# A change to a kernel

A Trainium2 kernel in raw Bass. Each change is traced through the code before it is run; then its result is given, and at the end why.

## The inputs

From the reference program:

~~~python
kernel_name = 'mk_adaln_d2_jaxref_r8_079e14'
~~~

The reference program's inputs, by name, type and shape:

~~~text
L0_attn_x: float32 [16, 512, 128]
L0_attn_A: float32 [128, 16, 16]
L0_attn_Bp: float32 [128, 16]
L0_attn_Cp: float32 [128, 16]
L0_attn_Dp: float32 [128]
L0_attn_Wg: float32 [128, 128]
L0_attn_bg: float32 [128]
L0_attn_gamma: float32 [128]
L0_attn_beta: float32 [128]
L0_ffn_gate_w: float32 [128, 8]
L0_ffn_gate_b: float32 [8]
L0_ffn_expert_w: float32 [8, 128, 128]
L0_ffn_expert_b: float32 [8, 128]
L0_c: float32 [16, 128]
L0_wmod: float32 [128, 768]
L1_attn_Wq: float32 [128, 128]
L1_attn_bq: float32 [128]
L1_attn_Wk: float32 [128, 128]
L1_attn_bk: float32 [128]
L1_attn_Wv: float32 [128, 128]
L1_attn_bv: float32 [128]
L1_attn_Wo: float32 [128, 128]
L1_attn_bo: float32 [128]
L1_ffn_norm_scale: float32 [128]
L1_ffn_gate_w: float32 [128, 8]
L1_ffn_gate_b: float32 [8]
L1_ffn_mlp1_w: float32 [8, 128, 512]
L1_ffn_mlp1_b: float32 [8, 512]
L1_ffn_mlp2_w: float32 [8, 256, 128]
L1_ffn_mlp2_b: float32 [8, 128]
L1_c: float32 [16, 128]
L1_wmod: float32 [128, 768]
~~~

## The kernel

This version passes the check below. Parts that the changes do not touch are left out, as marked.

~~~python
from contextlib import ExitStack
import concourse.bass as bass
from concourse import mybir
from concourse.alu_op_type import AluOpType as ALU
F32 = mybir.dt.float32
BF16 = mybir.dt.bfloat16
I32 = mybir.dt.int32
U32 = mybir.dt.uint32
ACT = mybir.ActivationFunctionType
AX = mybir.AxisListType
P = 128
D = 128
C = 4
N = 16
R = 8
# ... lines 16 to 18 left out
E = 8
I2 = 512
U = 4
EPS = 1e-5
# ... lines 23 to 28 left out
ROWS = ("ga_gamma", "ga_beta", "cb1", "sb1", "gb1")
def build(nc, a, out):
    B = a["x"].shape[0]
    NI = B // U
    TILES = B * C
    rows_dram = nc.dram_tensor("rows_dram", [B, len(ROWS) * D], F32).ap()
    taps_dram = nc.dram_tensor("taps_dram", [D, 2 * P], F32)
    ctx = ExitStack()
    names_used = []
    with ctx:
        def sb(name, shape, dt=F32, scope=ctx):
            names_used.append(name)
            return scope.enter_context(nc.sbuf_tensor(f"{name}_{len(names_used)}", shape, dt))
        phase_sems = []
        passed = nc.alloc_semaphore(name="passed")
        def sem(name):
            phase_sems.append(nc.alloc_semaphore(name=name))
            return phase_sems[-1]
        def hold(eng, semaphore, value, i=None):
            eng.wait_ge(semaphore, value)
            eng.sem_inc(passed, 1)
        def wait(eng, semaphore, value):
            eng.wait_ge(semaphore, value)
# ... lines 52 to 58 left out
        def k(name, parts=P):
            at, width = CON[name]
            return con[0:parts, at:at + width]
        ident = k("ident")
        def ps3(j):
            return ps[:, 3 * j:3 * j + 3, :].rearrange("p k n -> p (k n)")
        x_tok = sb("x_tok", [P, TILES, D])
# ... lines 66 to 71 stand in the diff
        toep = [sb(f"toep{u}", [P, R, P], scope=ssm) for u in range(U)]
        wg = sb("wg", [P, D], scope=ssm)
        bg = sb("bg", [P, 1], scope=ssm)
        with ExitStack() as sc:
# ... lines 76 to 125 left out
            s_rows = sem("s_rows")
# ... lines 127 to 161 left out
            with nc.Block() as block:
                @block.sync
                def _(sp):
# ... lines 165 to 171 left out
                    def load(b):
                        sp.dma_start(x_tok[:, b * C:(b + 1) * C, :], a["x"][b].rearrange("(c p) d -> p c d", p=P)).then_inc(s_x[b // U], 16)
# ... lines 174 to 178 left out
                    for j, name in enumerate(("gamma", "beta")):
                        sp.dma_start(vecs[:, j, :], a[name].partition_broadcast(B)).then_inc(s_par, 16)
# ... lines 181 to 187 left out
                    sp.wait_ge(s_rows, 1)
                    sp.dma_start(rows_dram, rowv[:, :, :].rearrange("b j d -> b (j d)")).then_inc(s_rout, 16)
# ... lines 190 to 198 left out
                def _(pool):
                    nc.gpsimd.memset(cbd[:, :, :], 0.0).then_inc(s_zero, 1)
                    nc.gpsimd.memset(dcol[:, :], 0.0).then_inc(s_zero, 1)
                    nc.gpsimd.memset(taps[:, :, 0:P], 0.0).then_inc(s_zero, 1)
                    nc.gpsimd.memset(states_of[:, :, CARRY, :], 0.0).then_inc(s_zero, 1)
                    def roots(i):
                        ts = slice(i * NT1, (i + 1) * NT1)
                        pool.wait_ge(s_mv, i + 1)
                        nc.gpsimd.tensor_scalar(rstd[:, ts], mv[:, ts, 1], EPS, None, ALU.add).then_inc(s_ve, 1)
                        pool.wait_ge(s_ve, i + 1)
                        nc.gpsimd.tensor_tensor(rstd[:, ts], rstd[:, ts], k("minus_half"), ALU.pow).then_inc(s_rs, 1)
                    pool.wait_ge(s_con, 16)
                    for i in range(NI):
                        roots(i)
                @block.vector
                def _(dve):
                    seen = [0]
                    def statistics(many):
                        for t in range(seen[0], seen[0] + many):
                            if t % NT1 == 0:
                                dve.wait_ge(s_x[t // NT1], 16 * U)
                            last = nc.vector.bn_stats(st[:, t, :], x_tok[:, t, :])
                        last.then_inc(s_st, many)
                        dve.wait_ge(s_st, seen[0] + many)
                        for t in range(seen[0], seen[0] + many):
                            last = nc.vector.bn_aggr(mv[:, t, :], st[:, t, :])
                            if t % NT1 == NT1 - 1:
                                last.then_inc(s_mv, 1)
                        seen[0] += many
# ... lines 228 to 249 left out
                    def gate_step(n):
# ... lines 251 to 271 left out
                        if n == 4:
                            nc.vector.tensor_scalar(mod_t[:, GA_BO, :], mod_t[:, GA1, :], bo[:, :], None, ALU.mult)
                            nc.vector.tensor_tensor(rowv[:, 0, :], ga0[:, :], vecs[:, 0, :], ALU.mult)
                            nc.vector.tensor_tensor(rowv[:, 1, :], ga0[:, :], vecs[:, 1, :], ALU.mult).then_inc(s_rows, 1)
# ... lines 276 to 287 left out
                    for lv in range(LEVELS):
                        m = 1 << lv
                        for q in range(FOURS):
# ... lines 291 to 303 left out
                            if slot == 17:
                                dve.wait_ge(s_zero, 1)
                                nc.vector.tensor_tensor(cbd[:, :, 0:R], ccol[:, :].unsqueeze(2).to_broadcast([P, G, R]),
                                                        k("group_of").unsqueeze(1).to_broadcast([P, G, R]), ALU.mult).then_inc(s_cbd, 1)
# ... lines 308 to 337 left out
                def _(act):
# ... lines 339 to 403 left out
                def _(pe):
# ... lines 405 to 496 left out
        with ExitStack() as sc:
# ... lines 498 to 509 left out
            s_c1 = [sem(f"p2_carry_product{j}") for j in range(2)]
            s_c2 = [sem(f"p2_carried{j}") for j in range(2)]
            s_cb = sem("p2_carry_spread")
# ... lines 513 to 518 stand in the diff
                      carried0=s_c2[0], carried1=s_c2[1], spread=s_cb, out_ps=s_y, kept=s_yc)
            class Group:
                def __init__(self, eng, i):
                    self.eng, self.i, self.made = eng, i, {}
                def value(self, per, k):
                    if isinstance(self.i, int):
                        return self.i * per + k
                    if (per, k) not in self.made:
                        self.made[per, k] = self.eng.snap(self.i * per + k)
# ... lines 528 to 530 left out
                def done(self, name, v):
                    if self.exists(v):
                        self.eng.wait_ge(s2[name], self.value(U, v + 1))
                def channels(self, v, first=0, many=R):
                    at = (self.i * U + v) * R + first
                    return xg[:, at:at + many, :] if isinstance(self.i, int) else xg[:, bass.ds(at, many), :]
            def groups(eng, body, back=0):
                for i in range(G // U):
# ... lines 539 to 546 stand in the diff
                            src = bass.AP(taps_dram, (g.i * U + v) * (R * 2 * P) + 1, [[1, P], [2 * P, R], [1, P]])
                            sp.dma_start(toep[v][:, :, :], src).then_inc(s_toep[v], 16)
                    groups(sp, body)
                    for u in range(U):
                        sp.wait_ge(s_toep[u], 16 * (G // U - 1))
                @block.scalar
                def _(act):
                    def body(g, steps):
                        for v in steps:
                            if g.exists(v - 4):
                                g.done("out_ps", v - 4)
                                nc.scalar.activation(g.channels(v - 4), ps[:, 4 + v % U, 0:R * TS].rearrange("p (r t) -> p r t", r=R), ACT.Copy).then_inc(s_yc, 1)
                    groups(act, body, back=4)
                @block.vector
                def _(dve):
# ... lines 562 to 566 left out
                    def body(g, steps):
                        for v in steps:
# ... lines 569 to 580 left out
                            if g.exists(v - 2):
# ... lines 582 to 584 left out
                                for c in range(1, C):
                                    src = by_chunk(ends[u][:, :], c - 1)
# ... lines 587 to 593 left out
                def _(pe):
# ... lines 595 to 625 left out
                                                                g.channels(v - 3, r, 1), start=False, stop=(r == R - 1))
                                last.then_inc(s_y, 1)
# ... lines 628 to 638 stand in the diff
            ebf = sb("ebf", [K3, D], scope=sc)
            ebr = sb("ebr", [K3, D], scope=sc)
            ebh = sb("ebh", [K3, D], BF16, scope=sc)
            ebx = sb("ebx", [K3, D], BF16, scope=sc)
# ... lines 643 to 649 stand in the diff
            xn = [sb(f"xn{w}", [P, C, D], scope=sc) for w in range(2)]
            f_t = [sb(f"f_t{w}", [P, C * P], scope=sc) for w in range(W)]
# ... lines 652 to 656 left out
            top = sb("top", [P, C, 8], scope=sc)
            idx = sb("idx", [P, C, 8], U32, scope=sc)
# ... lines 659 to 664 stand in the diff
            down = sb("down", [P, E], scope=sc)
            hot = sb("hot", [P, C, K3], scope=sc)
            TURN, BACK, LOGIT, HOT = 2, 3, 4, 5
            names = ("weights", "split", "y_mean", "x_mean", "mean2", "y_sum", "y_sq", "y_ve", "y_rs", "y_shift", "y_normed", "gamma", "beta", "joined",
                     "x_sum", "x_sq", "x_ve", "x_rs", "x_shift", "normed", "turned", "feat", "lg_ps", "equal", "down", "lg", "max", "idx", "idf", "hot",
                     "hot_ps", "hot_b", "masked", "product", "moe_t", "moe_ps", "added", "sum2", "sq2", "ve2", "rs2", "shift2")
            s = {nm: sem(f"moe_{nm}") for nm in names}
            s_rows = [sem(f"moe_rows{w}") for w in range(W)]
# ... lines 673 to 675 left out
            def tiles(ap, w):
                return ap[:, w * C:(w + 1) * C]
# ... lines 678 to 681 left out
            def done(eng, name, w):
                if exists(w):
                    eng.wait_ge(s[name], w + 1)
# ... lines 685 to 690 stand in the diff
                    eng.wait_ge(s[name], w * E + e + 1)
            with nc.Block() as block:
                @block.sync
                def _(sp):
# ... lines 695 to 702 stand in the diff
                        sp.dma_start(ebf[j * E:(j + 1) * E, :], a["eb0"]).then_inc(s["weights"], 16)
                    sp.dma_start(ew0[:, :, :], a["ew0"]).then_inc(s["weights"], 16)
# ... lines 705 to 711 stand in the diff
                        landed(sp, s_wide, w - W)
                        sp.dma_start(hot_dram[w % W], hot_b[w % W][0:E, :]).then_inc(s_kept[w % W], 16)
                    def spread(w):
                        expert(sp, "masked", w - W, E - 1)
                        landed(sp, s_kept, w)
                        sp.dma_start(wide[w % W][:, :, :], hot_dram[w % W].partition_broadcast(P)).then_inc(s_wide[w % W], 16)
                    load_ahead(0)
                    load_ahead(1)
                    for w in range(B):
                        load_ahead(w + 2)
# ... lines 722 to 728 stand in the diff
                    def means(w, summed, total, shift, mean):
                        if exists(w):
                            done(pool, summed, w)
                            nc.gpsimd.tensor_scalar(tiles(shift, w), tiles(total, w), 1.0 / D, None, ALU.mult).then_inc(s[mean], 1)
                    def scales(w, found, squares, rs, shift, mean, ve, made, shifted):
                        if exists(w):
                            done(pool, found, w)
                            nc.gpsimd.tensor_scalar(tiles(rs, w), tiles(squares, w), 1.0 / D ** 3, EPS, ALU.mult, ALU.add).then_inc(s[ve], 1)
                            done(pool, ve, w)
                            nc.gpsimd.tensor_tensor(tiles(rs, w), tiles(rs, w), k("minus_half")[:, 0:C], ALU.pow).then_inc(s[made], 1)
                            done(pool, made, w)
                            done(pool, mean, w)
                            nc.gpsimd.tensor_tensor(tiles(shift, w), tiles(shift, w), tiles(rs, w), ALU.mult).then_inc(s[shifted], 1)
                    def moments_mean(w):
                        done(pool, "y_sq", w)
                        nc.gpsimd.tensor_scalar(tiles(shift_y, w), moments[:, w * C:(w + 1) * C, 0], -1.0, None, ALU.mult).then_inc(s["y_mean"], 1)
                    def moments_scale(w):
                        done(pool, "y_sq", w)
                        nc.gpsimd.tensor_scalar(tiles(rs_y, w), moments[:, w * C:(w + 1) * C, 1], 1.0, EPS, ALU.mult, ALU.add).then_inc(s["y_ve"], 1)
                        done(pool, "y_ve", w)
                        nc.gpsimd.tensor_tensor(tiles(rs_y, w), tiles(rs_y, w), k("minus_half")[:, 0:C], ALU.pow).then_inc(s["y_rs"], 1)
# ... lines 750 to 755 stand in the diff
                        means(w, "x_sum", sum_x, shift_x, "x_mean")
                    def mean_2(w):
                        means(w, "sum2", sum_2, shift2, "mean2")
                    def scale_y(w):
                        scales(w, "y_sq", sq_y, rs_y, shift_y, "y_mean", "y_ve", "y_rs", "y_shift")
                    def scale_x(w):
                        scales(w, "x_sq", sq_x, rs_x, shift_x, "x_mean", "x_ve", "x_rs", "x_shift")
                    def scale_2(w):
# ... lines 764 to 773 stand in the diff
                    mean_y(10); scale_y(10); mean_2(2); scale_2(2); beta(10); mean_x(9); scale_x(9); mean_y(11); scale_y(11); mean_2(3)
                    scale_2(3); beta(11); mean_x(10); scale_x(10); mean_y(12); scale_y(12); mean_2(4); scale_2(4); beta(12); mean_x(11)
                    scale_x(11); mean_y(13); scale_y(13); mean_2(5); scale_2(5); beta(13); mean_x(12); scale_x(12); mean_y(14)
                    scale_y(14); mean_2(6); scale_2(6); beta(14); mean_x(13); scale_x(13); mean_y(15); scale_y(15); mean_2(7); scale_2(7)
                    beta(15); mean_x(14); scale_x(14); mean_2(8); scale_2(8); mean_x(15); scale_x(15); mean_2(9); scale_2(9); mean_2(10)
                    mean_2(11); mean_2(12); scale_2(10); scale_2(11); scale_2(12); mean_2(13); mean_2(14); scale_2(13); scale_2(14)
                    mean_2(15); scale_2(15)
                @block.scalar
                def _(act):
# ... lines 783 to 791 left out
                    def norm_y(w):
                        if exists(w):
                            done(act, "y_shift", w)
                            done(act, "joined", w - 2)
                            for c in range(C):
                                t = w * C + c
                                last = nc.scalar.activation(yn[w % 2][:, c, :], features_of(t), ACT.Identity, bias=shift_y[:, t:t + 1],
                                                            scale=rs_y[:, t:t + 1])
                            last.then_inc(s["y_normed"], 1)
                    def norm_x(w):
                        if exists(w):
                            done(act, "x_shift", w)
                            done(act, "turned", w - 2)
                            for c in range(C):
                                t = w * C + c
                                last = nc.scalar.activation(xn[w % 2][:, c, :], x_tok[:, t, :], ACT.Identity, bias=shift_x[:, t:t + 1],
                                                            scale=rs_x[:, t:t + 1])
                            last.then_inc(s["normed"], 1)
                    def feat(w):
                        if exists(w):
                            done(act, "turned", w)
                            expert(act, "masked", w - W, E - 1)
                            nc.scalar.activation(f_t[w % W][:, :], ps[:, TURN, :], ACT.Identity, bias=mod_t[:, SB0, w:w + 1],
                                                 scale=mod_t[:, CB0, w:w + 1]).then_inc(s["feat"], 1)
                    def hot_half(w):
                        if exists(w):
                            done(act, "hot_ps", w)
                            landed(act, s_kept, w - W)
                            nc.scalar.activation(hot_b[w % W][:, :], ps[0:K3, HOT, :], ACT.Copy).then_inc(s["hot_b"], 1)
# ... lines 821 to 825 left out
                    def squares_y(w):
                        squares(w, "y_sum", sum_y, sq_y, features_of, "y_sq", 0)
                    def squares_x(w):
# ... lines 829 to 836 stand in the diff
                    squares_x(8); scaled(3); feat(7); squares_y(10); norm_x(8); squares_2(2); norm_y(10); hot_half(6); squares_x(9)
                    scaled(4); feat(8); squares_y(11); norm_x(9); squares_2(3); norm_y(11); hot_half(7); squares_x(10); scaled(5); feat(9)
                    squares_y(12); norm_x(10); squares_2(4); norm_y(12); hot_half(8); squares_x(11); scaled(6); feat(10); squares_y(13)
                    norm_x(11); squares_2(5); norm_y(13); hot_half(9); squares_x(12); scaled(7); feat(11); squares_y(14); norm_x(12)
                    squares_2(6); norm_y(14); hot_half(10); squares_x(13); scaled(8); feat(12); squares_y(15); norm_x(13); squares_2(7)
                    norm_y(15); hot_half(11); squares_x(14); scaled(9); feat(13); norm_x(14); squares_2(8); hot_half(12); squares_x(15)
                    scaled(10); feat(14); norm_x(15); hot_half(13); squares_2(9); scaled(11); feat(15); hot_half(14); squares_2(10)
                    squares_2(11); hot_half(15); scaled(12); scaled(13); squares_2(12); scaled(14); squares_2(13); scaled(15)
                    squares_2(14); squares_2(15)
                @block.vector
                def _(dve):
                    def statistics(w):
                        for c in range(C):
                            last = nc.vector.bn_stats(halves[:, c, :], features_of(w * C + c))
                        last.then_inc(s["y_sum"], 1)
                        done(dve, "y_sum", w)
                        for c in range(C):
                            last = nc.vector.bn_aggr(moments[:, w * C + c, :], halves[:, c, :])
                        last.then_inc(s["y_sq"], 1)
                        done(dve, "y_sq", w)
                    def sum_features(w):
# ... lines 858 to 872 stand in the diff
                            done(dve, "joined", w)
                            nc.vector.tensor_reduce(tiles(sum_x, w), tiles(x_tok, w), AX.X, ALU.add, negate=True).then_inc(s["x_sum"], 1)
                    def best(w):
                        if exists(w):
                            done(dve, "lg_ps", w)
                            nc.vector.tensor_tensor(logit[:, :, :], ps[:, LOGIT, 0:C * E].rearrange("p (t e) -> p t e", e=E),
                                                    gb0[:, :, :].to_broadcast([P, C, E]), ALU.add).then_inc(s["lg"], 1)
                            done(dve, "lg", w)
                            nc.vector.tensor_reduce(largest[:, :], logit[:, :, :], AX.X, ALU.max).then_inc(s["max"], 1)
                            done(dve, "max", w)
                            nc.vector.tensor_tensor(equal[:, :, :], logit[:, :, :], largest[:, :].unsqueeze(2).to_broadcast([P, C, E]), ALU.is_equal).then_inc(s["equal"], 1)
                            done(dve, "equal", w)
                            nc.vector.tensor_tensor(equal[:, :, :], equal[:, :, :], down[:, :].unsqueeze(1).to_broadcast([P, C, E]), ALU.mult).then_inc(s["idx"], 1)
                            done(dve, "idx", w)
                            nc.vector.tensor_reduce(lowest[:, :], equal[:, :, :], AX.X, ALU.max).then_inc(s["idf"], 1)
                            done(dve, "idf", w)
                            done(dve, "hot_ps", w - 1)
                            nc.vector.tensor_tensor(hot[:, :, :].rearrange("p t (j e) -> p t j e", e=E),
                                                    down[:, :].unsqueeze(1).unsqueeze(1).to_broadcast([P, C, 3, E]),
                                                    lowest[:, :].unsqueeze(2).unsqueeze(3).to_broadcast([P, C, 3, E]), ALU.is_equal).then_inc(s["hot"], 1)
                    def added(w):
                        if exists(w):
                            done(dve, "moe_ps", w)
                            nc.vector.tensor_tensor(tiles(x_tok, w), tiles(x_tok, w), ps[:, BACK, :].rearrange("p (c d) -> p c d", c=C), ALU.add).then_inc(s["added"], 1)
                    def sum_x2(w):
                        if exists(w):
                            done(dve, "added", w)
                            nc.vector.tensor_reduce(tiles(sum_2, w), tiles(x_tok, w), AX.X, ALU.add, negate=True).then_inc(s["sum2"], 1)
                    def bias_pieces():
                        dve.wait_ge(s["weights"], 6 * 16)
                        nc.vector.tensor_scalar(down[:, :], k("iota"), -1.0, float(E), ALU.mult, ALU.add).then_inc(s["down"], 1)
                        dve.wait_ge(s["down"], 1)
                        for j in range(2):
                            nc.vector.tensor_scalar(which[:, j:j + 1], k("token", K3)[:, 0:1], float(1 - E * (j + 1)), 0.0, ALU.add, ALU.max).then_inc(s["split"], 1)
                        dve.wait_ge(s["split"], 2)
                        nc.vector.tensor_scalar(which[:, :], which[:, :], 1.0, None, ALU.min).then_inc(s["split"], 1)
                        dve.wait_ge(s["split"], 3)
                        for j in range(2):
                            nc.vector.tensor_copy(ebh[:, :], ebf[:, :]).then_inc(s["split"], 1)
                            dve.wait_ge(s["split"], 3 * j + 4)
                            nc.vector.tensor_scalar(ebr[:, :], ebh[:, :], which[:, j:j + 1], None, ALU.mult).then_inc(s["split"], 1)
                            dve.wait_ge(s["split"], 3 * j + 5)
                            nc.vector.tensor_tensor(ebf[:, :], ebf[:, :], ebr[:, :], ALU.subtract).then_inc(s["split"], 1)
                            dve.wait_ge(s["split"], 3 * j + 6)
                        nc.vector.tensor_copy(ebx[:, :], ebf[:, :]).then_inc(s["split"], 1)
                    def mask(w, e):
                        if e == 0:
# ... lines 920 to 928 stand in the diff
                    mask(2, 2); mask(2, 3); mask(2, 4); mask(2, 5); mask(2, 6); joined(7); added(1); sum_x1(7); mask(2, 7); mask(3, 0)
                    sum_features(9); mask(3, 1); gamma(8); mask(3, 2); sum_x2(1); mask(3, 3); best(5); mask(3, 4); joined(8); mask(3, 5)
                    added(2); mask(3, 6); sum_x1(8); mask(3, 7); mask(4, 0); sum_features(10); mask(4, 1); gamma(9); mask(4, 2); sum_x2(2)
                    mask(4, 3); best(6); mask(4, 4); joined(9); mask(4, 5); added(3); mask(4, 6); sum_x1(9); mask(4, 7); mask(5, 0)
                    sum_features(11); mask(5, 1); gamma(10); mask(5, 2); sum_x2(3); mask(5, 3); best(7); mask(5, 4); joined(10)
                    mask(5, 5); added(4); mask(5, 6); sum_x1(10); mask(5, 7); mask(6, 0); sum_features(12); mask(6, 1); gamma(11)
                    mask(6, 2); sum_x2(4); mask(6, 3); best(8); mask(6, 4); joined(11); mask(6, 5); added(5); mask(6, 6); sum_x1(11)
                    mask(6, 7); mask(7, 0); sum_features(13); mask(7, 1); gamma(12); mask(7, 2); sum_x2(5); mask(7, 3); best(9)
# ... lines 937 to 949 left out
                def _(pe):
# ... lines 951 to 1011 left out
                    product(13, 5); product(13, 6); turn_back(12); product(13, 7); bias(14); product(14, 0); product(14, 1)
                    product(14, 2); product(14, 3); product(14, 4); product(14, 5); product(14, 6); product(14, 7); bias(15)
# ... lines 1014 to 1019 stand in the diff
        S = 2
        SP = S * P
# ... lines 1022 to 1026 left out
        room = xg[:, :, :].rearrange("p d t -> p (d t)") if D * TILES >= E * WB + 2 * E * D else sb("room", [P, E * WB + 2 * E * D])
        w1b1 = room[:, 0:E * WB]
        V = 8
        GT = 4
# ... lines 1031 to 1052 left out
        with ExitStack() as sc:
# ... lines 1054 to 1070 left out
            W = 4
            PB = 8
            KB = 3
            rows = [sb(f"rows{u}", [P, 3, D], scope=sc) for u in range(W)]
# ... lines 1075 to 1125 left out
            s_rows = [sem(f"p3_rows{u}") for u in range(W)]
# ... lines 1127 to 1167 left out
            class Tiles:
# ... lines 1169 to 1178 left out
                def done(self, name, v, alone=False):
                    if self.exists(v):
                        (hold if alone else wait)(self.eng, m[name], self.value(V, v + 1))
                def landed(self, sems, v, per=1):
                    if self.exists(v):
                        wait(self.eng, sems[v % V], self.value(16 * per, 16 * per * (v // V) + 16 * per))
                def grouped(self, name, v, per=1, k=1, alone=False):
                    if self.exists(v):
                        (hold if alone else wait)(self.eng, m[name], self.value(per * V // GT, per * (v // GT) + k))
# ... lines 1188 to 1202 left out
            def need(eng, name, count):
                if count > seen.get((eng, name), 0):
                    eng.wait_ge(s[name], count)
# ... lines 1206 to 1218 left out
            with nc.Block() as block:
                @block.sync
                def _(sp):
                    sp.dma_start(bkf[:, :], a["bqkv"][D:QK].partition_broadcast(3)).then_inc(s["first"], 16)
                    sp.dma_start(wqkv[:, :], a["Wqkv_t"]).then_inc(s["first"], 16)
                    sp.dma_start(b2f, a["b2"].rearrange("e d -> (e d)").partition_broadcast(3)).then_inc(m["bias"], 16)
# ... lines 1225 to 1235 left out
                    sp.dma_start(gb[:, 0, :], a["gb1"].partition_broadcast(P)).then_inc(s["weights"], 16)
                    def load(w):
                        sp.dma_start(rows[w % W][:, :, :], rows_dram[w:w + 1, 2 * D:5 * D].rearrange("o (j d) -> (o j) d", d=D).partition_broadcast(P)).then_inc(
                            s_rows[w % W], 16)
# ... lines 1240 to 1246 left out
                    sp.dma_start(number[:, :], a["numbers"][0:BT].partition_broadcast(P)).then_inc(s["experts"], 16)
# ... lines 1248 to 1251 left out
                    for u in range(W):
                        sp.wait_ge(s_rows[u], 16 * (B // W))
# ... lines 1254 to 1264 left out
                    def body(t, steps):
# ... lines 1266 to 1270 left out
                        if isinstance(t.i, int) and t.i == 0:
                            sp.dma_start(gates[:, :, :], rows_dram[:, 4 * D:5 * D].partition_broadcast(P)).then_inc(s_gate, 16)
# ... lines 1273 to 1287 left out
                def _(pool):
# ... lines 1289 to 1343 left out
                def _(act):
# ... lines 1345 to 1367 left out
                    def payload(w):
                        if exists(w):
# ... lines 1370 to 1374 left out
                            nc.scalar.activation(pay[w % PB][:, :, D:D + 1], place[:, :].unsqueeze(2), ACT.Copy, bias=float(2 * C * P * w)).then_inc(s["pay"], 1)
# ... lines 1376 to 1459 left out
                    def feat(w):
                        if exists(w):
                            need(act, "turned", w + 1)
                            need(act, "k_ps", w - 1)
                            need(act, "q_ps", w - 1)
                            need(act, "v_ps", w - 1)
                            nc.scalar.activation(f_t[w % 2][:, :], ps[:, X_TURN, :], ACT.Identity, bias=mod_t[:, SA1, w:w + 1],
                                                 scale=mod_t[:, CA1, w:w + 1]).then_inc(s["feat"], 1)
# ... lines 1468 to 1563 left out
                    for b in range(B):
                        act.wait_ge(s_total, b + 1)
                        act.dma_start(out[b].rearrange("(c p) d -> p c d", p=P), x_tok[:, b * C:(b + 1) * C, :]).then_inc(s_done, 16)
                    act.wait_ge(s_done, 16 * B)
                @block.vector
                def _(dve):
# ... lines 1570 to 1586 left out
                    nc.vector.tensor_copy(bk3[0:3, :, :], bkf[:, :].unsqueeze(1).to_broadcast([3, C, D])).then_inc(s["split"], 1)
# ... lines 1588 to 1604 left out
                    nc.vector.tensor_copy(earlier[:, :], k("before"))
# ... lines 1606 to 1609 left out
                    nc.vector.tensor_scalar(slot0[:, :], k("iota"), float(CAP), None, ALU.mult).then_inc(s["init"], 1)
# ... lines 1611 to 1691 left out
                    def modulated(w):
                        if exists(w):
                            dve.wait_ge(s_rows[w % W], 16 * (w // W) + 16)
                            need(dve, "normed", w + 1)
                            nc.vector.tensor_tensor(h4[w % 2][:, :, :], h4[w % 2][:, :, :], rows[w % W][:, 0:1, :].to_broadcast([P, C, D]), ALU.mult).then_inc(s["cb"], 1)
                            need(dve, "cb", w + 1)
                            nc.vector.tensor_tensor(h4[w % 2][:, :, :], h4[w % 2][:, :, :], rows[w % W][:, 1:2, :].to_broadcast([P, C, D]), ALU.add).then_inc(s["h4"], 1)
                    def gated(w):
                        if exists(w):
                            need(dve, "h4", w + 1)
                            need(dve, "x4", w - 1)
                            nc.vector.tensor_tensor(gx[w % 2][:, :, :], h4[w % 2][:, :, :], rows[w % W][:, 2:3, :].to_broadcast([P, C, D]), ALU.mult).then_inc(s["gx"], 1)
# ... lines 1704 to 1707 left out
                    def logits(w):
                        if exists(w):
                            need(dve, "lg_back", w + 1)
                            need(dve, "idx", w)
                            nc.vector.tensor_tensor(logit[:, :, :], ps[:, LOGIT, 0:P].rearrange("p (t e) -> p t e", t=C)[:, :, 0:E],
                                                    gb[:, :, :].to_broadcast([P, C, E]), ALU.add).then_inc(s["lg"], 1)
# ... lines 1714 to 1719 left out
                    def chosen(w):
                        if exists(w):
# ... lines 1722 to 1732 left out
                            nc.vector.tensor_tensor(hot[:, :, :, :], k("iota").unsqueeze(1).unsqueeze(1).to_broadcast([P, 2, C, E]),
                                                    idf[:, :, :].unsqueeze(3).to_broadcast([P, 2, C, E]), ALU.is_equal).then_inc(s["hot"], 1)
# ... lines 1735 to 1745 left out
                    def ranked(w):
                        if exists(w):
                            need(dve, "rank_ps", w + 1)
                            need(dve, "sel", w)
                            nc.vector.tensor_tensor(rank[:, :, :], ps[:, RANK, 0:C * E].rearrange("p (e t) -> p t e", e=E),
                                                    slot0[:, :].unsqueeze(1).to_broadcast([P, C, E]), ALU.add).then_inc(s["rank"], 1)
                    def placed(w):
                        if exists(w):
                            need(dve, "rank", w + 1)
                            need(dve, "pos", w)
                            nc.vector.tensor_tensor(sel[:, :, :, :], hot[:, :, :, :], rank[:, :, :].unsqueeze(1).to_broadcast([P, 2, C, E]), ALU.mult).then_inc(s["sel"], 1)
# ... lines 1757 to 1768 left out
                    def numbers():
# ... lines 1770 to 1772 left out
                        nc.vector.tensor_scalar(beside[:, :, 0], number[:, :], float(SP), float(2 * TILES * P), ALU.mult, ALU.add).then_inc(s["beside"], 1)
# ... lines 1774 to 1844 left out
                    def weights_and_places(t, v):
                        gs_, tiles = slice(v, v + GT), t.at(v, GT)
# ... lines 1847 to 1859 left out
                        nc.vector.tensor_tensor(own[:, 1, gs_, :], own[:, 1, gs_, :], surplus[:, tiles].unsqueeze(2).to_broadcast([P, GT, S]), ALU.max).then_inc(m["own"], 1)
                        t.grouped("own", v, 4, 3)
                        nc.vector.tensor_tensor(own[:, 1, gs_, :], own[:, 1, gs_, :], beside[:, tiles, :], ALU.min).then_inc(m["own"], 1)
# ... lines 1863 to 1892 left out
                    def scaled(b):
                        dve.wait_ge(s_sum, b + 1)
                        nc.vector.tensor_tensor(part[b % Q][:, :, 1, :], part[b % Q][:, :, 0, :], gates[:, b:b + 1, :].to_broadcast([P, C, D]), ALU.mult).then_inc(s_scaled, 1)
                    def total(b):
                        dve.wait_ge(s_scaled, b + 1)
                        xs = x_tok[:, b * C:(b + 1) * C, :]
                        nc.vector.tensor_tensor(xs, xs, part[b % Q][:, :, 1, :], ALU.add).then_inc(s_total, 1)
# ... lines 1900 to 1905 left out
                def _(pe):
# ... lines 1907 to 2203 left out
def constants():
    import numpy as np
    q = np.arange(P)
    parts = dict(
        ident=np.eye(P),
        upto=q[:, None] <= q[None],
        before=q[:, None] < q[None],
# ... lines 2211 to 2213 left out
        iota=np.broadcast_to(np.arange(E), (P, E)),
# ... lines 2215 to 2217 left out
        minus_half=np.full((P, 16), -0.5))
    return np.concatenate([parts[name] for name in CON], 1).astype(np.float32)
def layouts(i):
# ... lines 2221 to 2225 left out
    tiles = i["L0_attn_x"].shape[0] * C
    return dict(
# ... lines 2228 to 2233 left out
        gamma=i["L0_attn_gamma"], beta=i["L0_attn_beta"], bo=i["L1_attn_bo"][:, None],
# ... lines 2235 to 2256 left out
~~~

## The check

Each version is built for the chip and then run in the instruction-level simulator with its race detector on. The run must end, and the outputs must be finite and agree with the reference within bounds. A version can fail by a data race, a semaphore race, a deadlock, NaN or inf, wrong values, a read of memory that it has not written, or a refusal by the build. The simulator fills memory that was never written with NaN and refuses most reads of bytes that still belong to an earlier tile. The race detector takes semaphore waits and drains, with what follows from them, as order. Queue order serves between TensorE's matmuls and transposes, except in the row-tile case below; on another engine it does not order a compute instruction's write after an earlier compute instruction's read, whatever the distance. It also counts as data races, when nothing orders them, two engines on one PSUM bank and 32-partition quadrant, reads included; two matmuls from different row tiles of one tiling mode into one bank and quadrant; and two Pool instructions in which different Q7 cores both read or both write the same 16 partitions, the cores being counted from each operand's start partition. A wait on an engine's compute instruction covers its earlier compute instructions. Most reads of SBUF or PSUM bytes last written under another tensor's name are refused, padding included.

## Change 1, to the kernel above

~~~diff
--- before.py
+++ after.py
@@ -66,6 +66,11 @@
         xg = sb("xg", [P, D, TILES])
         mod_t = sb("mod_t", [P, 9, B])
         SA0, CA0, SB0, CB0, GB0, SA1, CA1, GA1, GA_BO = range(9)
+        W = 4
+        rs2 = sb("rs2", [P, TILES])
+        shift2 = sb("shift2", [P, TILES])
+        front = ExitStack()
+        rows = [sb(f"rows{w}", [P, 2, D], scope=front) for w in range(W)]
         ssm = ExitStack()
         states_of = sb("states_of", [P, G, 3, P], scope=ssm)
         TO_STATE, CARRY, TO_OUT = range(3)
@@ -513,6 +518,8 @@
             s_y = sem("p2_outputs")
             s_yc = sem("p2_outputs_kept")
             s_z = sem("p2_cleared")
+            s_ahead = sem("p2_rows_ahead")
+            s_offset = sem("p2_offsets_added")
             def by_chunk(ap, c):
                 return ap.rearrange("p (b c) -> p b c", c=C)[:, :, c]
             s2 = dict(ends_ps=s_e, masked=s_em, ends=s_er, carry_ps0=s_c1[0], carry_ps1=s_c1[1],
@@ -539,8 +546,18 @@
                     body(Group(eng, i), range(U))
                 body(Group(eng, G // U), range(back))
             with nc.Block() as block:
+                @block.gpsimd
+                def _(pool):
+                    pool.wait_ge(s_ahead, W * 16)
+                    for w in range(W):
+                        xs = x_tok[:, w * C:(w + 1) * C, :]
+                        nc.gpsimd.tensor_tensor(xs, xs, rows[w][:, 1:2, :].to_broadcast([P, C, D]), ALU.add).then_inc(s_offset, 1)
+                    pool.wait_ge(s_offset, W)
                 @block.sync
                 def _(sp):
+                    for w in range(W):
+                        src = rows_dram[w:w + 1, 0:2 * D]
+                        sp.dma_start(rows[w][:, :, :], src.rearrange("o (j d) -> (o j) d", d=D).partition_broadcast(P)).then_inc(s_ahead, 16)
                     def body(g, steps):
                         for v in steps if g.i else ():
                             g.done("out_ps", v - U)
@@ -628,11 +645,8 @@
                     groups(pe, body, back=3)
         ssm.close()
         end_phase()
-        rs2 = sb("rs2", [P, TILES])
-        shift2 = sb("shift2", [P, TILES])
         NT = U * C
         with ExitStack() as sc:
-            W = 4
             K3 = 3 * E
             hot_dram = nc.dram_tensor("hot_dram", [W, E, C * P], BF16).ap()
             ew0 = sb("ew0", [P, E, D], scope=sc)
@@ -643,7 +657,6 @@
             which = sb("which", [K3, 2], scope=sc)
             gw0 = sb("gw0", [P, E], scope=sc)
             gb0 = sb("gb0", [P, 1, E], scope=sc)
-            rows = [sb(f"rows{w}", [P, 2, D], scope=sc) for w in range(W)]
             sum_y, sq_y, rs_y, shift_y, sum_x, sq_x, rs_x, shift_x, sum_2, sq_2 = (sb(f"stat{j}", [P, TILES], scope=sc) for j in range(10))
             junk = [sb(f"junk{j}", [P, C, D], scope=sc) for j in range(3)]
             yn = [sb(f"yn{w}", [P, C, D], scope=sc) for w in range(2)]
@@ -659,6 +672,7 @@
             idf = sb("idf", [P, C, 1], scope=sc)
             halves = sb("halves", [P, C, 6], scope=sc)
             moments = sb("moments", [P, 6 * C, 2], scope=sc)
+            moments_x = sb("moments_x", [P, 2 * C, 2], scope=sc)
             equal = sb("equal", [P, C, E], scope=sc)
             largest = sb("largest", [P, C], scope=sc)
             lowest = sb("lowest", [P, C], scope=sc)
@@ -685,6 +699,12 @@
             def landed(eng, sems, w):
                 if exists(w):
                     eng.wait_ge(sems[w % W], 16 * (w // W) + 16)
+            def rows_landed(eng, w):
+                if W <= w < B:
+                    eng.wait_ge(s_rows[w % W], 16 * (w // W))
+            def offset(eng, w):
+                if W <= w < B:
+                    eng.wait_ge(s["beta"], w + 1 - W)
             def expert(eng, name, w, e):
                 w, e = w + e // E, e % E
                 if exists(w):
@@ -695,8 +715,6 @@
                     def load(w):
                         src = rows_dram[w:w + 1, 0:2 * D]
                         sp.dma_start(rows[w % W][:, :, :], src.rearrange("o (j d) -> (o j) d", d=D).partition_broadcast(P)).then_inc(s_rows[w % W], 16)
-                    for w in range(W):
-                        load(w)
                     sp.dma_start(gw0[:, :], a["gw0"]).then_inc(s["weights"], 16)
                     sp.dma_start(gb0[:, 0, :], a["gb0"].partition_broadcast(P)).then_inc(s["weights"], 16)
                     for j in range(3):
@@ -705,7 +723,7 @@
                     def load_ahead(w):
                         if exists(w + W):
                             done(sp, "gamma", w)
-                            done(sp, "beta", w)
+                            offset(sp, w)
                             load(w + W)
                     def kept(w):
                         done(sp, "hot_b", w)
@@ -722,7 +740,7 @@
                         kept(w)
                         spread(w)
                     for w in range(W):
-                        landed(sp, s_rows, B - W + w)
+                        rows_landed(sp, B - W + w)
                         landed(sp, s_wide, B - W + w)
                 @block.gpsimd
                 def _(pool):
@@ -750,6 +768,17 @@
                         done(pool, "y_rs", w)
                         done(pool, "y_mean", w)
                         nc.gpsimd.tensor_tensor(tiles(shift_y, w), tiles(shift_y, w), tiles(rs_y, w), ALU.mult).then_inc(s["y_shift"], 1)
+                    def x_mean(w):
+                        done(pool, "x_sq", w)
+                        nc.gpsimd.tensor_scalar(tiles(shift_x, w), moments_x[:, w * C:(w + 1) * C, 0], -1.0, None, ALU.mult).then_inc(s["x_mean"], 1)
+                    def x_scale(w):
+                        done(pool, "x_sq", w)
+                        nc.gpsimd.tensor_scalar(tiles(rs_x, w), moments_x[:, w * C:(w + 1) * C, 1], 1.0, EPS, ALU.mult, ALU.add).then_inc(s["x_ve"], 1)
+                        done(pool, "x_ve", w)
+                        nc.gpsimd.tensor_tensor(tiles(rs_x, w), tiles(rs_x, w), k("minus_half")[:, 0:C], ALU.pow).then_inc(s["x_rs"], 1)
+                        done(pool, "x_rs", w)
+                        done(pool, "x_mean", w)
+                        nc.gpsimd.tensor_tensor(tiles(shift_x, w), tiles(shift_x, w), tiles(rs_x, w), ALU.mult).then_inc(s["x_shift"], 1)
                     def mean_y(w):
                         means(w, "y_sum", sum_y, shift_y, "y_mean")
                     def mean_x(w):
@@ -764,10 +793,11 @@
                         scales(w, "sq2", sq_2, rs2, shift2, "mean2", "ve2", "rs2", "shift2")
                     def beta(w):
                         if exists(w):
-                            landed(pool, s_rows, w)
+                            rows_landed(pool, w)
                             nc.gpsimd.tensor_tensor(tiles(x_tok, w), tiles(x_tok, w), rows[w % W][:, 1:2, :].to_broadcast([P, C, D]), ALU.add).then_inc(s["beta"], 1)
-                    moments_mean(0); moments_scale(0); moments_mean(1); moments_scale(1); moments_mean(2); beta(0); moments_scale(2); moments_mean(3); beta(1); moments_scale(3)
-                    mean_x(0); mean_x(1); scale_x(0); scale_x(1); beta(2); beta(3); beta(4); moments_mean(4); moments_mean(5); moments_scale(4); moments_scale(5)
+                    moments_mean(0); moments_scale(0); moments_mean(1); moments_scale(1); moments_mean(2); moments_scale(2)
+                    x_mean(0); x_scale(0); x_mean(1); x_scale(1); moments_mean(3); moments_scale(3); moments_mean(4); moments_scale(4); beta(4)
+                    moments_mean(5); moments_scale(5)
                     beta(5); beta(6); mean_x(2); mean_y(6); mean_y(7); mean_y(8); scale_y(6); scale_x(2); mean_x(3); mean_x(4); scale_x(3)
                     scale_x(4); scale_y(7); beta(7); mean_x(5); mean_x(6); scale_y(8); scale_x(5); scale_x(6); mean_2(0); scale_2(0)
                     beta(8); mean_x(7); scale_x(7); mean_y(9); scale_y(9); mean_2(1); scale_2(1); beta(9); mean_x(8); scale_x(8)
@@ -829,8 +859,8 @@
                         squares(w, "x_sum", sum_x, sq_x, lambda t: x_tok[:, t, :], "x_sq", 2)
                     def squares_2(w):
                         squares(w, "sum2", sum_2, sq_2, lambda t: x_tok[:, t, :], "sq2", 1)
-                    norm_y(0); norm_y(1); norm_y(2); squares_x(0); squares_x(1); norm_y(3); norm_x(0); norm_x(1); feat(0); squares_y(6)
-                    squares_y(7); feat(1); hot_half(0); norm_y(4); norm_y(5); hot_half(1); squares_x(2); squares_x(3); squares_x(4)
+                    norm_y(0); norm_y(1); norm_x(0); feat(0); norm_x(1); norm_y(2); feat(1); hot_half(0); norm_y(3); squares_y(6)
+                    hot_half(1); squares_y(7); norm_y(4); norm_y(5); squares_x(2); squares_x(3); squares_x(4)
                     norm_x(2); norm_y(6); feat(2); norm_x(3); norm_x(4); scaled(0); feat(3); hot_half(2); norm_y(7); squares_y(8); feat(4)
                     squares_x(5); hot_half(3); squares_x(6); scaled(1); norm_x(5); squares_2(0); norm_x(6); feat(5); norm_y(8)
                     hot_half(4); squares_x(7); scaled(2); feat(6); squares_y(9); norm_x(7); squares_2(1); norm_y(9); hot_half(5)
@@ -858,15 +888,25 @@
                         if exists(w):
                             nc.vector.tensor_reduce(tiles(sum_y, w), xg[:, :, w * C:(w + 1) * C].rearrange("p d c -> p c d"), AX.X, ALU.add,
                                                     negate=True).then_inc(s["y_sum"], 1)
+                    def statistics_x(w):
+                        done(dve, "joined", w)
+                        for c in range(C):
+                            last = nc.vector.bn_stats(halves[:, c, :], x_tok[:, w * C + c, :])
+                        last.then_inc(s["x_sum"], 1)
+                        done(dve, "x_sum", w)
+                        for c in range(C):
+                            last = nc.vector.bn_aggr(moments_x[:, w * C + c, :], halves[:, c, :])
+                        last.then_inc(s["x_sq"], 1)
+                        done(dve, "x_sq", w)
                     def gamma(w):
                         if exists(w):
                             done(dve, "y_normed", w)
-                            landed(dve, s_rows, w)
+                            rows_landed(dve, w)
                             nc.vector.tensor_tensor(yn[w % 2][:, :, :], yn[w % 2][:, :, :], rows[w % W][:, 0:1, :].to_broadcast([P, C, D]), ALU.mult).then_inc(s["gamma"], 1)
                     def joined(w):
                         if exists(w):
                             done(dve, "gamma", w)
-                            done(dve, "beta", w)
+                            offset(dve, w)
                             nc.vector.tensor_tensor(tiles(x_tok, w), tiles(x_tok, w), yn[w % 2][:, :, :], ALU.add).then_inc(s["joined"], 1)
                     def sum_x1(w):
                         if exists(w):
@@ -920,9 +960,9 @@
                             landed(dve, s_wide, w)
                         expert(dve, "product", w, e - 4)
                         nc.vector.tensor_tensor(masked[e % 4][:, :], f_t[w % W][:, :], wide[w % W][:, e, :], ALU.mult).then_inc(s["masked"], 1)
-                    statistics(0); statistics(1); statistics(2); statistics(3); gamma(0); joined(0); gamma(1); sum_x1(0)
-                    joined(1); sum_x1(1); statistics(4); statistics(5); gamma(2); sum_features(6); bias_pieces(); sum_features(7)
-                    best(0); gamma(3); joined(2); joined(3); sum_x1(2); sum_x1(3); best(1); sum_features(8); gamma(4); gamma(5); joined(4)
+                    statistics(0); statistics(1); statistics(2); gamma(0); joined(0); statistics_x(0); gamma(1); joined(1); statistics_x(1)
+                    statistics(3); statistics(4); best(0); bias_pieces(); gamma(2); joined(2); sum_x1(2); statistics(5); best(1); gamma(3)
+                    joined(3); sum_x1(3); sum_features(6); sum_features(7); sum_features(8); gamma(4); gamma(5); joined(4)
                     joined(5); sum_x1(4); sum_x1(5); mask(0, 0); mask(0, 1); mask(0, 2); mask(0, 3); mask(0, 4); mask(0, 5); mask(0, 6)
                     mask(0, 7); mask(1, 0); mask(1, 1); mask(1, 2); gamma(6); best(2); mask(1, 3); joined(6); sum_x1(6); mask(1, 4)
                     best(3); gamma(7); mask(1, 5); mask(1, 6); added(0); mask(1, 7); sum_x2(0); best(4); mask(2, 0); mask(2, 1)
@@ -1014,6 +1054,7 @@
                     turn_back(13); product(15, 0); product(15, 1); product(15, 2); product(15, 3); turn_back(14); product(15, 4)
                     product(15, 5); product(15, 6); product(15, 7); turn_back(15)
         end_phase()
+        front.close()
         QK = 2 * D
         VE = HD + 1
         PAY = D + 4
~~~

### Trace

1. Hunks in order.
 - `rs2`, `shift2` and `rows` (four `[P, 2, D]` tiles, scope `front`) move ahead of `ssm`; `W = 4` moves with them.
 - New phase 2 semaphores `s_ahead`, `s_offset`.
 - New phase 2 Pool block adds `rows[w][:, 1:2, :]` to `x_tok` for w = 0..3; SP loads those rows.
 - Old allocations removed; `moments_x [P, 2*C, 2]` is new.
 - `rows_landed` and `offset` replace `landed` on `s_rows` and `done` on `beta`; the four opening loads go.
 - Pool gains `x_mean`, `x_scale`; its schedule loses beta(0..3).
 - ACT order changes; squares_x(0), squares_x(1) go.
 - DVE gains `statistics_x`; its schedule is reordered, `best(0)` and `bias_pieces()` included.
 - `front.close()` after the MoE phase.

2. Does the scope nesting hold? `front` is entered before `ssm`; `ssm` closes after phase 2, `sc` after the MoE phase, then `front`. Last in, first out. `rs2` and `shift2` sit in the outer context and survive into the last phase. The allocation order is sound.

3. Phase 2 rows. SP issues four DMAs, each `.then_inc(s_ahead, 16)`; Pool waits for `W * 16` = 64, the full sum, so all four have landed. Each add takes x_tok `[P, 4, 128]` with a row broadcast over 4, all SBUF, legal on Pool. The four adds touch disjoint tiles, and each in-place add has every core on its own partitions. `pool.wait_ge(s_offset, W)` ends at 4. Phase 2's printed code works on `xg`, `ps`, `toep`, not `x_tok`. This closes.

4. Row counts in the MoE phase, B = 16. `load_ahead(0)` waits for gamma 1, then load(4) brings `s_rows[0]` to 16; `rows_landed(4)` asks `16 * (4 // 4)` = 16. For w = 9, load(9) is the second on slot 1, 32, and 16 * 2 = 32 is asked. For w = 15, 48 against three loads (7, 11, 15). SP's last waits ask 48 on each slot. They agree.

5. Beta counts. The Pool list runs beta(4) to beta(15) once each; after beta(4) the semaphore is 1, and `offset(eng, 4)` asks 4 + 1 - 4 = 1; for 15 it asks 12 and 12 are made. For w < 4 no wait is needed, since phase 2's adds were waited for on Pool before the block ended. `load_ahead(0)` overwrites `rows[0]` after gamma(0), and its other reader finished in phase 2. The counts hold.

6. Does `halves`, shared by `statistics` and `statistics_x`, collide? Each routine ends with `done(dve, "y_sq", w)` or `done(dve, "x_sq", w)`, so its `bn_aggr` reads are finished before the next `bn_stats` writes. `moments_x` rows 0..7 are written for w = 0, 1 and read by Pool after `x_sq`. Mixed incrementers: DVE raises `x_sq` to 2, and `squares_x(2)` on ACT waits for `x_sum` 3, which `sum_x1(2)` makes after `statistics_x(1)` is finished. `y_sq` likewise: `statistics(5)` is waited out before `sum_features(6)`. No semaphore race there.

7. The x values for w = 0, 1: shift = -mean, rs = (var + EPS)^-0.5, shift * rs. This is the same form as `moments_scale`. In-place Pool steps are separated by `x_ve`, `x_rs`, `x_mean` waits. The arithmetic agrees.

8. Early cross-engine order as printed. DVE: statistics(0..2), gamma(0), joined(0), statistics_x(0), gamma(1), joined(1), statistics_x(1). Pool supplies y_shift 0..2, then x_shift 0, 1. ACT: norm_y(0), norm_y(1), norm_x(0), feat(0), norm_x(1), norm_y(2). beta(6) needs load(6), which needs gamma(2), which needs norm_y(2) and `best(0)`; all their Pool inputs come earlier in Pool's list. PE's order stands in lines left out; no cycle appears in what is printed.

9. Now the new DVE order: `statistics(3); statistics(4); best(0); bias_pieces(); gamma(2)`. The removed text had `bias_pieces(); sum_features(7)` followed by `best(0)`. Does `best` read anything that `bias_pieces` makes? `best` holds `equal[:, :, :], down[:, :].unsqueeze(1).to_broadcast([P, C, E]), ALU.mult`, and again `down[:, :].unsqueeze(1).unsqueeze(1)` as first input of the `hot` compare. The write of `down` is `nc.vector.tensor_scalar(down[:, :], k("iota"), -1.0, float(E), ...).then_inc(s["down"], 1)` inside `bias_pieces`. `best` has no wait on `s["down"]`; it relied on position alone.

10. Does another line fill `down` first? It is allocated as `sb("down", [P, E], scope=sc)` in this phase, a fresh name, so bytes from an earlier phase would be under another name. `s["down"]` is raised only in `bias_pieces` among the printed lines, and its wait asks 1, matching a single writer. DVE issues in list order, and `best(0)` additionally waits on `equal` and `idx` before going on, so its multiply by `down` finishes before `bias_pieces` even begins. The read therefore meets bytes nothing has written under that name, on every schedule. The values expected are 8 - iota, 8 down to 1; instead the bytes are NaN fill or an old tensor's.

11. A second effect: the `hot` compare reads `down`, and the next write of `down` follows only `dve.wait_ge(s["weights"], 6 * 16)`, with no wait on `hot`. The Vector page of the Trainium skill speaks of reads after writes; by the check's rule, queue order does not order this write after that read. This is a possible race too, but it needs the later write.

12. Ranking: the multiply in `best(0)` comes first and is certain, ahead of the unordered overwrite and ahead of any NaN carried to an output. The forecast is a refusal of the read of `down` before it was written.

Verdict before the run: it reads memory that it has not written, or goes out of bounds (chance of passing: 3 in 100).

### Result

The version read memory that it had not written, or went out of bounds.

~~~text
RuntimeError: Attempt to read data for sbuf tensor down_119 (id: 124) accessed memory that's potentially conflicting with
  - wmod_30 (line 41, 
~~~

## Trying a fix

Steps 9 and 10 found this: `best(0)` reads `down` ahead of `bias_pieces()`. In the message, `down_119` (id 124) is that tensor; `wmod_30` names the earlier tensor whose bytes lie there. Line 41 goes with `wmod_30`, and the text is cut after it.

~~~diff
--- before.py
+++ after.py
@@ -962,5 +962,5 @@
                         nc.vector.tensor_tensor(masked[e % 4][:, :], f_t[w % W][:, :], wide[w % W][:, e, :], ALU.mult).then_inc(s["masked"], 1)
                     statistics(0); statistics(1); statistics(2); gamma(0); joined(0); statistics_x(0); gamma(1); joined(1); statistics_x(1)
-                    statistics(3); statistics(4); best(0); bias_pieces(); gamma(2); joined(2); sum_x1(2); statistics(5); best(1); gamma(3)
+                    statistics(3); statistics(4); bias_pieces(); best(0); gamma(2); joined(2); sum_x1(2); statistics(5); best(1); gamma(3)
                     joined(3); sum_x1(3); sum_features(6); sum_features(7); sum_features(8); gamma(4); gamma(5); joined(4)
                     joined(5); sum_x1(4); sum_x1(5); mask(0, 0); mask(0, 1); mask(0, 2); mask(0, 3); mask(0, 4); mask(0, 5); mask(0, 6)
~~~

`bias_pieces()` now writes `down` and waits for `s["down"]` before `best(0)` reads it, and no later write remains to race with those reads. Its only outside wait is for six weight loads, which SP issues before `load_ahead(0)`, so no cycle enters. No count or space total changes. The remaining risk is PE's left-out order against the new schedules, or a fault that the early stop hid. Chance of passing: 85 in 100.

The patched version passed the check.

The run confirms that with `bias_pieces()` ahead of `best(0)` the whole change passes; the patched version was not run on a chip. The patch cures the fault: `down` is written, and the write waited for, before any `best` reads it. It gives up only the early place of `best(0)`, which now comes after the wait for six weight loads. That PE's left-out order fits is borne out for the simulator.

## Why change 1 failed

The check refuses most reads of SBUF or PSUM bytes last written under another tensor's name, `best(0)`'s read of `down` included, and that rule decides the case. `best` has no wait on `s["down"]`. Before the change, `bias_pieces(); sum_features(7)` stood in front of `best(0)`, so list order and the wait inside `bias_pieces` protected both of its reads.

On a chip, by the code alone, `lowest` and `hot` for the first group would be computed from leftover bytes. Not run.

The trace in hindsight. Steps 9 and 10 decided it. The message settles the choice that step 10 left open, "NaN fill or an old tensor's": it was an old tensor's bytes.

The second fault of step 11, the overwrite of `down` after the `hot` read, is absent from the patched version, where the write precedes every `best`.

To carry over. When a change reorders a hand-written list of calls on one engine, look up, for each call whose place against another changes, every buffer it reads that a call in the same list writes. Check that the call which writes the value it needs still stands before it, and that the write is waited for before the read, above all where the reading call has no wait of its own on that write.
